# A change to a kernel

A Trainium2 kernel in Tile for eight cores. Each change is traced through the code before it is run; then its result is given, and at the end why.

## The inputs

From the reference program:

~~~python
kernel_name = 'mk_seq_preln_d2_jaxref_r8_228978'
~~~

The reference program's inputs, by name, type and shape, before any split over the cores:

~~~text
L0_attn_x: bfloat16 [8, 512, 128]
L0_attn_Wq: bfloat16 [128, 128]
L0_attn_Wk: bfloat16 [128, 128]
L0_attn_Wv: bfloat16 [128, 128]
L0_attn_Wbeta: bfloat16 [128, 4]
L0_attn_Wo: bfloat16 [128, 128]
L0_attn_g_norm: bfloat16 [32]
L0_ffn_ln1_g: bfloat16 [128]
L0_ffn_ln1_b: bfloat16 [128]
L0_ffn_ln2_g: bfloat16 [128]
L0_ffn_ln2_b: bfloat16 [128]
L0_ffn_wq: bfloat16 [128, 128]
L0_ffn_bq: bfloat16 [128]
L0_ffn_wk: bfloat16 [128, 128]
L0_ffn_bk: bfloat16 [128]
L0_ffn_wv: bfloat16 [128, 128]
L0_ffn_bv: bfloat16 [128]
L0_ffn_wo: bfloat16 [128, 128]
L0_ffn_bo: bfloat16 [128]
L0_ffn_gate_w: bfloat16 [128, 8]
L0_ffn_gate_b: bfloat16 [8]
L0_ffn_w1: bfloat16 [8, 128, 512]
L0_ffn_b1: bfloat16 [8, 512]
L0_ffn_w2: bfloat16 [8, 512, 128]
L0_ffn_b2: bfloat16 [8, 128]
L1_attn_w_qkv: bfloat16 [128, 3072]
L1_attn_w_out: bfloat16 [1024, 128]
L1_attn_b_out: bfloat16 [128]
L1_attn_ln_gamma: bfloat16 [128]
L1_attn_ln_beta: bfloat16 [128]
L1_ffn_w_freq_real: bfloat16 [128, 128]
L1_ffn_w_freq_imag: bfloat16 [128, 128]
L1_ffn_bias: bfloat16 [128]
~~~

## The kernel

This version passes the check below. Parts that the changes do not touch are left out, as marked.

~~~python
import math
import numpy as np
import ml_dtypes
import concourse.tile as tile
import concourse.bass as bass
from concourse import mybir
from concourse.kernels.custom_comms.mesh import tile_mesh_allgather_device
BF = mybir.dt.bfloat16
F32 = mybir.dt.float32
AF = mybir.ActivationFunctionType
OP = mybir.AluOpType
AX = mybir.AxisListType
BIG = -1.0e30
L0_SHIFT = 70.0
L0_LIMIT = 150.0
L1_LIMIT = 76.0
L0_THR = (L0_LIMIT * math.sqrt(8.0)) ** 2
L1_THR = (L1_LIMIT * math.sqrt(32.0) / 128.0) ** 4
def input_shard_spec():
    return {"L0_attn_x": (("core_a", "core_b", "hbm"), None, None)}
def _consts():
    i = np.arange(128)
    cols = {}
    parts = []
    def add(name, a):
        a = np.asarray(a, np.float32).reshape(128, -1)
        cols[name] = (sum(p.shape[1] for p in parts), a.shape[1])
        parts.append(a)
# ... lines 29 to 41 left out
    def addf(name, a):
        a = np.asarray(a, np.float32).reshape(128, -1)
        fcols[name] = (sum(p.shape[1] for p in fparts), a.shape[1])
        fparts.append(a)
# ... lines 46 to 56 left out
def kernel(tc, ins, outs):
    nc = tc.nc
    out = outs[0]
    V, S, G, T, Y = nc.vector, nc.scalar, nc.gpsimd, nc.tensor, nc.sync
# ... lines 61 to 64 left out
    with tc.sbuf_pool(name="w", bufs=1) as wp, tc.sbuf_pool(name="wk", bufs=2) as wk, tc.psum_pool(name="ps", bufs=1) as pp:
        x0 = wp.tile([128, 4, 128], BF, name="x0")
        Y.dma_start(x0[:], ins["L0_attn_x"][0].rearrange("(t p) f -> p t f", p=128))
        wA = wp.tile([128, 388], BF, name="wA")
# ... lines 69 to 72 left out
        cb = wp.tile([128, cbf.shape[1]], BF, name="cb")
        Y.dma_start(cb[:], cbf_d[:, :])
        epst = {}
        for e in (1e-5, 1e-6, 1e-10):
            epst[e] = wp.tile([128, 1], F32, name="eps%d" % len(epst))
            V.memset(epst[e][:], e)
        identt = wp.tile([128, 128], BF, name="identt")
# ... lines 80 to 82 left out
        cfs = wp.tile([128, cf.shape[1]], F32, name="cfs")
        C = lambda n: cb[:, ccol[n][0]:ccol[n][0] + ccol[n][1]]
        CF = lambda n: cfs[:, fcol[n][0]:fcol[n][0] + fcol[n][1]]
        def load(name, shape, src, dt=BF, eng=None):
            t = wp.tile(shape, dt, name=name)
            (eng or Y).dma_start(t[:], src)
            return t
        vecs = ["L0_ffn_ln1_g", "L0_ffn_ln1_b", "L0_ffn_ln2_g", "L0_ffn_ln2_b", "L0_ffn_bq", "L0_ffn_bv"]
        vt = wp.tile([128, 8], BF, name="vt")
        vtf = wp.tile([128, 8], F32, name="vtf")
# ... lines 93 to 102 left out
        rows = wp.tile([128, 4, 128], BF, name="rows")
# ... lines 104 to 108 left out
        WoG = wp.tile([128, 128], BF, name="WoG")
# ... lines 110 to 113 left out
        w1 = load("w1", [128, 8, 512], ins["L0_ffn_w1"].rearrange("e h f -> h e f"))
        w2 = load("w2", [128, 8, 4, 128], ins["L0_ffn_w2"].rearrange("e (c p) h -> p e c h", p=128))
        b1r = load("b1r", [32, 128], ins["L0_ffn_b1"].rearrange("e (c f) -> (e c) f", f=128))
        b2r = wp.tile([40, 128], BF, name="b2r")
# ... lines 118 to 122 left out
        def rep(name, key):
            t = wp.tile([128, 128], BF, name=name)
            Y.dma_start(t[:], ins[key].rearrange("(o f) -> o f", o=1).to_broadcast([128, 128]))
            return t
# ... lines 127 to 130 left out
        def bank(dt=F32, n=512, tag=None):
            bankno[0] += 1
            return pp.tile([128, n], dt, name="bk", tag=tag or ("m", "pva", "m", "pvb")[bankno[0] % 4], bufs=1 if (tag or ("m", "pva", "m", "pvb")[bankno[0] % 4]) != "m" else 2)
        def pair():
            return pp.tile([128, 2, 512], F32, name="pr", tag="sc", bufs=2)
        def row_attention(n, dh, scale, q_of, k_of, mask, v_of, o_of):
            for h in range(n):
                for q in range(4):
                    qm = wk.tile([128, 128], BF, name="sqm", tag="sqm")
# ... lines 140 to 142 left out
                    mx = wk.tile([128, 4], F32, name="smx", tag="smx")
                    V.tensor_reduce(mx[:, 0:1], ps[:], axis=AX.X, op=OP.max)
                    V.tensor_scalar_mul(mx[:, 1:2], mx[:, 0:1], -scale)
                    P = wk.tile([128, 2, 4, 128], BF, name="P", tag="P", bufs=4)[:, 0].rearrange("p a b -> p (a b)")
# ... lines 147 to 151 left out
                    PT_ = wk.tile([128, 2, 4, 128], BF, name="P", tag="P", bufs=4)[:, 0].rearrange("p a b -> p (a b)")
# ... lines 153 to 157 left out
        def flag_reg(cnt, n, name):
            p = bank(tag="m")
            T.matmul(p[0:1, 0:1], lhsT=cnt, rhs=one[0:n, :], start=True, stop=True)
            f = wp.tile([1, 1], mybir.dt.int32, name=name)
            V.tensor_copy(f[:], p[0:1, 0:1])
            return f
        m16 = wp.tile([128, 16], BF, name="m16")
        G.tensor_copy(m16[:], CF("mask16"))
        one = wp.tile([128, 1], BF, name="one")
        G.memset(one[:], 1.0)
        def stats(src, nm):
            st = wk.tile([128, 4, 6], F32, name="st", tag="st")
            mv = wp.tile([128, 4, 2], F32, name="mv" + nm)
            for t in range(4):
                V.bn_stats(st[:, t, :], src[:, t, :])
            for t in range(4):
                V.bn_aggr(mv[:, t, :], st[:, t, :])
            return mv
        def epsc(e):
            return epst[e][:, 0:1]
        def ln(dst, src, eps, scale=1.0):
            S.activation(dst, src, AF.Ln, bias=epsc(eps), scale=scale)
        def mexp(dst):
            S.activation(dst, dst, AF.Exp, scale=-0.5)
        def rsqrt(dst, src, eps, scale=1.0):
            ln(dst, src, eps, scale)
            mexp(dst)
        mv = stats(x0, "a")
        rs = wp.tile([128, 4], F32, name="rsa")
        rsqrt(rs[:], mv[:, :, 1], 1e-5)
        xh = wp.tile([128, 4, 128], BF, name="xh")
        xT = wp.tile([128, 512], BF, name="xT")
# ... lines 190 to 195 left out
        sq = wp.tile([128, 4, 256], BF, name="sq")
        ss = wp.tile([128, 4, 8], F32, name="ss")
# ... lines 198 to 204 left out
        rn = wp.tile([128, 4, 8], F32, name="rn")
        S.activation(rn[:], ss[:], AF.Ln)
        S.activation(rn[:], rn[:], AF.Exp, scale=-0.5)
        be = wp.tile([128, 4, 4], F32, name="be")
# ... lines 209 to 212 left out
        qk = wp.tile([128, 4, 8, 32], BF, name="qk")
        R = wp.tile([128, 4, 2, 4, 32], BF, name="R")
# ... lines 215 to 220 left out
        qT, kT, kbT = [wp.tile([128, 512], BF, name=n) for n in ("qT", "kT", "kbT")]
# ... lines 222 to 226 left out
        Q1 = wp.tile([128, 8, 4, 512], BF, name="Q1")
# ... lines 228 to 232 left out
        XX = wp.tile([128, 2, 2, 8, 32], BF, name="XX")
        L8 = wp.tile([128, 2, 8, 32], BF, name="L8")
        L32 = wp.tile([128, 2, 8, 32], BF, name="L32")
        bcm = lambda m, n: C(m).unsqueeze(1).to_broadcast([128, n, 128])
        bc8 = lambda m: C(m).unsqueeze(1).to_broadcast([128, 8, 32])
        def gram_blocks(lh, rh, evac):
            for hp in range(2):
                pr = pair()
                for t in range(4):
                    for hh in range(2):
                        h = 2 * hp + hh
                        for b in range(4):
                            cs = slice(t * 128 + 32 * b, t * 128 + 32 * b + 32)
                            T.matmul(pr[32 * b:32 * b + 32, hh, t * 32:(t + 1) * 32], lhsT=lh[32 * h:32 * h + 32, cs], rhs=rh[32 * h:32 * h + 32, cs], start=True, stop=True, tile_position=(32 * h, 32 * b))
                ac = wk.tile([128, 8, 32], BF, name="ac", tag="ac", bufs=4)
                S.copy(ac[:].rearrange("p (h t) j -> p h (t j)", h=2), pr[:, :, 0:128])
                evac(hp, ac[:])
        def ev_a(f, a):
            V.tensor_tensor(L8[:, f], a, bc8("m8"), OP.mult)
            G.tensor_tensor(L32[:, f], a, bc8("m32"), OP.mult)
            V.tensor_tensor(XX[:, f, 0], a, bc8("m1"), OP.mult)
            V.tensor_tensor(XX[:, f, 0], XX[:, f, 0], bc8("id"), OP.add)
        def ev_at(f, a):
            V.tensor_tensor(XX[:, f, 1], a, bc8("m1t"), OP.mult)
            V.tensor_tensor(XX[:, f, 1], XX[:, f, 1], bc8("id"), OP.add)
        def gram(lh, rh, evac):
            for hp in range(2):
                pr = pair()
                for t in range(4):
                    for hh in range(2):
                        h = 2 * hp + hh
                        sl = slice(32 * h, 32 * h + 32)
                        T.matmul(pr[:, hh, t * 128:(t + 1) * 128], lhsT=lh[sl, t * 128:(t + 1) * 128], rhs=rh[sl, t * 128:(t + 1) * 128], start=True, stop=True)
                evac(hp, pr[:].rearrange("p h (t j) -> p (h t) j", j=128))
        def diag(out, lhsT, rhs):
            for q in range(8):
                for b in range(4):
                    sl = slice(32 * b, 32 * b + 32)
                    T.matmul(out[sl, q, :], lhsT=lhsT[sl, q, :], rhs=rhs[sl, q, :], start=True, stop=True, tile_position=(32 * b, 32 * b))
# ... lines 272 to 278 left out
        for L, last in ((L8, False), (L32, True)):
            NT = wk.tile([128, 2, 8, 32], BF, name="NT", tag="NT")
# ... lines 281 to 285 left out
            for it in range(2):
                for f in range(2):
                    p = bank()
                    diag(v32(p, 0), NT[:, f], Yc[f])
                    y = wk.tile([128, 8, 32], BF, name="Yh", tag="Yh", bufs=6)
                    V.tensor_tensor(y[:], XX[:, f, 0], v32(p, 0), OP.subtract)
                    Yc[f] = y[:]
            if not last:
                XN = wk.tile([128, 2, 2, 8, 32], BF, name="XN", tag="XN")
            else:
                gram(kbT, kT, lambda hp, p: S.copy(hv(Af, hp), p))
                X32T = wk.tile([128, 2, 8, 32], BF, name="X32T", tag="X32T")
# ... lines 298 to 305 left out
            if not last:
                XX = XN
        pt = bank(BF)
        T.transpose(pt[:, 0:32], b1r[:], ident[0:32, 0:32])
        b1T = wp.tile([128, 32], F32, name="b1T")
        V.tensor_copy(b1T[:], pt[:, 0:32])
        nb = wp.tile([128, 32], F32, name="nb")
        V.tensor_scalar_mul(nb[:], b1T[:], -1.0)
        nbr = wp.tile([128, 32], F32, name="nbr")
        V.tensor_scalar(nbr[:], nb[:], 0.0, -1.0, OP.max, OP.mult)
        RB = wp.tile([128, 8, 4, 40], BF, name="RB")
        RA = wp.tile([128, 4, 4, 40], BF, name="RA")
        nbo = wp.tile([128, 32], F32, name="nbo")
        V.tensor_scalar(nbo[:], b1T[:], 0.0, -1.0, OP.max, OP.mult)
        RBo = wp.tile([128, 8, 40], BF, name="RBo")
# ... lines 321 to 348 left out
        U0 = wp.tile([128, 4, 4, 32], F32, name="U0")
        W = wp.tile([128, 4, 4, 32], BF, name="W")
        WT = wp.tile([128, 4, 128], BF, name="WT")
        Z = Z0
        for it in range(3):
# ... lines 354 to 376 left out
            Z = Zn
# ... lines 378 to 382 left out
        U = wp.tile([128, 4, 128], BF, name="U")
        Sb = wp.tile([128, 4, 128], BF, name="Sb")
# ... lines 385 to 401 left out
        x1, xl = [wp.tile([128, 4, 128], F32, name=n) for n in ("x1", "xl")]
        hnT = wp.tile([128, 512], BF, name="hnT")
        hsum = wp.tile([128, 4], F32, name="hsum")
        osq, on, oT = [wp.tile([128, 4, 128], d, name=n) for n, d in (("osq", F32), ("on", BF), ("oT", BF))]
        oss, r1, v2 = [wp.tile([128, 4, n], F32, name=m) for m, n in (("oss", 4), ("r1", 1), ("v2", 1))]
        mv = wp.tile([128, 4, 2], F32, name="mvb")
        xh2 = wp.tile([128, 4, 128], BF, name="xh2")
        def chunk(t):
            o = po2[t // 2][:, t % 2, 0:128]
            d = {}
            def a0():
                S.activation(osq[:, t], o, AF.Square)
                V.tensor_reduce(oss[:, t], osq[:, t].rearrange("p (g d) -> p g d", d=32), axis=AX.X, op=OP.add)
            def a1():
                rsqrt(oss[:, t], oss[:, t], 1e-5, scale=1.0 / 32)
                V.tensor_tensor(on[:, t].rearrange("p (h d) -> p h d", d=32), o.rearrange("p (g d) -> p g d", d=32), oss[:, t].unsqueeze(2).to_broadcast([128, 4, 32]), OP.mult)
            def a2():
                pt = bank(BF, tag="m")
                T.transpose(pt[:, 0:128], on[:, t], ident)
                S.copy(oT[:, t], pt[:, 0:128])
            def a3():
                py = bank(tag="pvb")
                T.matmul(py[:, 0:128], lhsT=oT[:, t], rhs=WoG[:], start=True, stop=True)
                V.tensor_tensor(x1[:, t], py[:, 0:128], x0[:, t], OP.add)
            def a4():
                st = wk.tile([128, 6], F32, name="st2", tag="st2")
                V.bn_stats(st[:], x1[:, t])
                V.bn_aggr(mv[:, t], st[:])
            def a5():
                ln(v2[:, t], mv[:, t, 1:2], 1e-10, scale=1.0 + 1e-5)
                mexp(v2[:, t])
                V.tensor_scalar(xh2[:, t], x1[:, t], mv[:, t, 0:1], v2[:, t], OP.subtract, OP.mult)
            def a6():
                pt = bank(BF, tag="pva")
                T.transpose(pt[:, 0:128], xh2[:, t], ident)
                S.activation(hnT[:, t * 128:(t + 1) * 128], pt[:, 0:128], AF.Identity, bias=b1c, scale=g1, accum_out=hsum[:, t:t + 1])
# ... lines 438 to 443 left out
        hbar = wp.tile([128, 4], BF, name="hbar")
# ... lines 445 to 447 left out
        kbar = wp.tile([128, 1], F32, name="kbar")
        V.tensor_reduce(kbar[:], pk[:, 0:4], axis=AX.X, op=OP.add)
        KT = wp.tile([128, 512], BF, name="KT")
        QT = wp.tile([128, 512], BF, name="QT")
# ... lines 452 to 457 left out
        n2 = wp.tile([16, 2], F32, name="n2")
        for i, src in enumerate((QT, KT)):
            sq_ = wk.tile([128, 512], BF, name="qs", tag="qs")
# ... lines 461 to 465 left out
        cntb = wp.tile([16, 1], BF, name="cntb")
# ... lines 467 to 472 left out
        Va = wp.tile([128, 4, 16, 9], BF, name="Va")
# ... lines 474 to 479 left out
        bvp = wp.tile([128, 128], BF, name="bvp")
# ... lines 481 to 483 left out
        cb0 = wp.tile([128, 128], BF, name="cb0")
        V.tensor_tensor(cb0[:], pc[:, 0:128], bo_r, OP.add)
        nsh = wp.tile([128, 1], F32, name="nsh")
        G.memset(nsh[:], -L0_SHIFT)
        e0T = wp.tile([128, 128], BF, name="e0T")
# ... lines 489 to 491 left out
        with tc.If(unsafe > 0):
            ob_s = wk.tile([128, 4, 128], BF, name="ob_s", tag="ob_s", bufs=1)
# ... lines 494 to 496 left out
            with tc.For_i(0, 4) as i:
                flat = lambda a: a.rearrange("p o d -> p (o d)")
                obq = wk.tile([128, 128], BF, name="obq", tag="obq")
# ... lines 500 to 502 left out
                oq = wk.tile([128, 128], BF, name="obT", tag="obT")
# ... lines 504 to 513 left out
        ORD = {mybir.EngineType.PE, mybir.EngineType.Activation}
        class Pipe:
            def __init__(self):
                self.todo = []
                self.now = 0
                self.seq = 0
            def later(self, fns, first=1, step=1, pre=False, at=None):
                for i, f in enumerate(fns):
                    self.seq += 1
                    self.todo.append((self.now + (at[i] if at else first + i * step), self.seq, f, pre))
            def due(self, now, pre):
                run = sorted(x for x in self.todo if x[0] <= now and x[3] == pre)
                self.todo = [x for x in self.todo if x not in run]
                for x in run:
                    x[2]()
            def go(self, units, scale, bias):
                scs = {}
                def score(i):
                    if i < len(units):
                        scs[i] = pair()
                        units[i][0](scs[i])
                with tc.manual_schedule(engines=ORD):
                    self.now = -2
                    self.due(-1, False)
                    score(0)
                    score(1)
                    for i, (_, pvf) in enumerate(units):
                        self.now = i
                        P = wk.tile([128, 2, 4, 128], BF, name="P", tag="P", bufs=4)
                        S.activation(P[:].rearrange("p k h q -> p k (h q)"), scs.pop(i)[:], AF.Exp, scale=scale, bias=bias)
                        self.due(i, True)
                        score(i + 2)
                        self.due(i, False)
                        pvf(P)
                    n = len(units)
                    while self.todo:
                        self.now = n
                        self.now = n
                        self.due(n, True)
                        self.due(n, False)
                        n += 1
        yadd = wp.tile([128, 4, 128], F32, name="yadd")
        G.memset(yadd[:], 0.0)
        x2 = wp.tile([128, 4, 128], F32, name="x2")
        x12 = wp.tile([128, 4, 128], F32, name="x12")
        hn2T = wp.tile([128, 512], BF, name="hn2T")
        ohT = wp.tile([128, 512], BF, name="ohT")
        b2f = wp.tile([40, 128], F32, name="b2f")
        b2x = wp.tile([128, 128], BF, name="b2x")
        G.memset(b2x[:], 0.0)
        b2r32 = wp.tile([40, 128], F32, name="b2r32")
        b2y = wp.tile([128, 128], BF, name="b2y")
        G.memset(b2y[:], 0.0)
        wr32, wi32, win, re, imn = [wp.tile([128, 128], F32, name=n) for n in ("wr32", "wi32", "win", "re", "imn")]
# ... lines 568 to 570 left out
        M = wp.tile([128, 128], BF, name="M")
        tr2 = wp.tile([128, 8], F32, name="tr2")
        cntc = wp.tile([32, 1], BF, name="cntc")
        flagc = []
        def const_c(g):
            d = {}
            def f0():
                pg = bank(tag="m")
                for i in range(2):
                    w = wqkv[:, i * 1024 + g * 128:i * 1024 + (g + 1) * 128]
                    T.matmul(pg[:, i * 128:(i + 1) * 128], lhsT=w, rhs=w, start=True, stop=True)
                d["G"] = gg = wk.tile([128, 2, 128], BF, name="gg", tag="gg")
                V.tensor_tensor(gg[:], pg[:, 0:256].rearrange("p (i j) -> p i j", i=2), C("blk").unsqueeze(1).to_broadcast([128, 2, 128]), OP.mult)
            def f1():
                gg = d["G"]
                pg = bank(tag="m")
                for i in range(2):
                    T.matmul(pg[:, i * 128:(i + 1) * 128], lhsT=gg[:, i], rhs=gg[:, 1 - i], start=True, stop=True)
                pt_ = wk.tile([128, 128], F32, name="ptr", tag="ptr")
                V.tensor_copy(pt_[:], pg[:, 128:256])
                V.tensor_tensor(pt_[:], pt_[:], pg[:, 0:128], OP.mult)
                V.tensor_reduce(tr2[:, g:g + 1], pt_[:], axis=AX.X, op=OP.add)
            return [f0, f1]
        def const_flag():
            pg = bank(tag="m")
            T.matmul(pg[0:4, 0:8], lhsT=CF("mask4"), rhs=tr2[:], start=True, stop=True)
            c8 = wk.tile([4, 8], F32, name="c8", tag="c8")
            V.tensor_scalar(c8[:], pg[0:4, 0:8], L1_THR, None, OP.is_gt)
            V.tensor_reduce(cntc[0:4, :], c8[:], axis=AX.X, op=OP.max)
            flagc.append(flag_reg(cntc[0:4, :], 4, "flagc"))
        hold_b = {}
        def const_b2(part):
            def f():
                if part == 0:
                    hold_b["p"] = bank(tag="pvb")
                pt = hold_b["p"]
                e = part
                for c in range(4):
                    o = (e % 2) * 128
                    T.matmul(pt[0:40, o:o + 128], lhsT=RB[:, e, c, :], rhs=w2[:, e, c, :], start=(e == 0 and c == 0), stop=True, skip_group_check=True)
                    if e % 2:
                        T.matmul(pt[0:40, 256:384], lhsT=RA[:, e // 2, c, :], rhs=w2[:, e, c, :], start=False, stop=True, skip_group_check=True)
                if part == 7:
                    V.tensor_tensor(b2r32[:], pt[0:40, 0:128], b2r[:], OP.add)
                    for x, o in ((b2x, 128), (b2y, 256)):
                        V.tensor_tensor(b2f[:], pt[0:40, o:o + 128], b2r32[:], OP.add)
                        V.tensor_copy(x[0:40, :], b2f[:])
                        V.tensor_tensor(x[32:40, :], b2f[32:40, :], x[32:40, :], OP.subtract)
            return f
        def const_m(l0, r0, l1, r1, dst, mul):
            def f():
                pf = bank(tag="m")
                T.matmul(pf[:, 0:128], lhsT=l0[:], rhs=CF(r0), start=True, stop=False)
                T.matmul(pf[:, 0:128], lhsT=l1[:], rhs=CF(r1), start=False, stop=True)
                V.tensor_scalar_mul(dst[:], pf[:, 0:128], mul)
            return f
        pipe = Pipe()
        K1 = wp.tile([128, 8, 512], BF, name="K1")
        V1 = wp.tile([128, 4, 32, 33], BF, name="V1")
        G.memset(V1[:, :, :, 32:33], 1.0)
        def projK(g, eng, lo=0, hi=512):
            p = bank(tag="m")
            T.matmul(p[:, lo:hi], lhsT=wqkv[:, 1024 + g * 128:1024 + (g + 1) * 128], rhs=xcT[:, lo:hi], start=True, stop=True)
            eng(K1[:, g, lo:hi], p[:, lo:hi])
        def projQ(g, eng, lo=0, hi=512, pool=2):
            p = bank(tag="m")
            T.matmul(p[:, lo:hi], lhsT=wqkv[:, g * 128:(g + 1) * 128], rhs=xcT[:, lo:hi], start=True, stop=True)
            qs = wk.tile([128, 512], BF, name="qs", tag="qs")
            eng(qs[:, lo:hi], p[:, lo:hi])
            for h in range(4):
                e = G if h >= pool else V
                e.tensor_scalar(Q1[:, g, h, lo:hi], qs[:, lo:hi], CF("mask4")[:, h:h + 1], 1.0, OP.mult, OP.mult)
        def projV(t, c, eng):
            p = bank(tag="m")
            T.matmul(p[:], lhsT=xcT[:, t * 128:(t + 1) * 128], rhs=wqkv[:, 2048 + c * 512:2048 + (c + 1) * 512], start=True, stop=True)
            eng(V1[:, t, c * 16:(c + 1) * 16, 0:32], p[:].rearrange("p (h d) -> p h d", d=32))
        mine = wp.tile([128, 4, 128], BF, name="mine")
        every = [wp.tile([128, 8, 128], BF, name="every%d" % q) for q in range(4)]
        OT = [wp.tile([128, 8, 128], BF, name="OT%d" % q) for q in range(4)]
        def flushB(q, pv):
            d = {}
            def s0():
                v = pv[:, 0:144].rearrange("p (h d) -> p h d", d=9)
                rc = wk.tile([128, 16], F32, name="rc", tag="rc")
                V.reciprocal(rc[:], v[:, :, 8])
                ob = wk.tile([128, 128], BF, name="ob", tag="ob")
                V.tensor_tensor(ob[:].rearrange("p (h d) -> p h d", d=8), v[:, :, 0:8], rc[:].unsqueeze(2).to_broadcast([128, 16, 8]), OP.mult)
                d["ob"] = ob
            def s1():
                pt = bank(BF, tag="m")
                T.transpose(pt[:, 0:128], d["ob"][:], ident)
                obT = wk.tile([128, 128], BF, name="obT", tag="obT")
                V.tensor_copy(obT[:], pt[:, 0:128])
                d["obT"] = obT
            def s2():
                p = bank(tag="m")
                T.matmul(p[:, 0:128], lhsT=d["obT"][:], rhs=wo[:], start=True, stop=False)
                T.matmul(p[:, 0:128], lhsT=e0T[:], rhs=cb0[:], start=False, stop=True)
                V.tensor_tensor(x2[:, q, :], p[:, 0:128], xl[:, q, :], OP.add)
                st = wk.tile([128, 6], F32, name="st2", tag="st2")
                d["mv"] = mv = wk.tile([128, 2], F32, name="mv2", tag="mv2")
                V.bn_stats(st[:], x2[:, q, :])
                V.bn_aggr(mv[:], st[:])
                G.tensor_tensor(x12[:, q, :], x1[:, q, :], x2[:, q, :], OP.add)
            def s3a():
                d["r"] = wk.tile([128, 1], F32, name="r2", tag="r2")
                ln(d["r"][:], d["mv"][:, 1:2], 1e-5)
            def s3():
                r = d["r"]
                mexp(r[:])
                xn = wk.tile([128, 128], BF, name="xn", tag="xn")
                V.tensor_scalar(xn[:], x2[:, q, :], d["mv"][:, 0:1], r[:, 0:1], OP.subtract, OP.mult)
                d["xn"] = xn
            def s4():
                pt = bank(BF, tag="m")
                T.transpose(pt[:, 0:128], d["xn"][:], ident)
                V.tensor_scalar(hn2T[:, q * 128:(q + 1) * 128], pt[:, 0:128], g2, b2c, OP.mult, OP.add)
            def s5():
                pl = bank(tag="m")
                T.matmul(pl[:, 0:8], lhsT=hn2T[:, q * 128:(q + 1) * 128], rhs=gw[:], start=True, stop=False)
                T.matmul(pl[:, 0:8], lhsT=e0T[:], rhs=gb_r, start=False, stop=True)
                lg = wk.tile([128, 8], F32, name="lg", tag="lg")
                V.tensor_copy(lg[:], pl[:, 0:8])
                mx = wk.tile([128, 8], F32, name="mx", tag="mx")
                ix = wk.tile([128, 8], mybir.dt.uint32, name="ix", tag="ix")
                ixf = wk.tile([128, 1], F32, name="ixf", tag="ixf")
                V.max(mx[:], lg[:])
                V.max_index(ix[:], mx[:], lg[:])
                V.tensor_copy(ixf[:], ix[:, 0:1])
                oh = wk.tile([128, 128], BF, name="oh", tag="oh")
                V.tensor_scalar(oh[:], CF("slot"), ixf[:, 0:1], None, OP.is_equal)
                d["oh"] = oh
            def s6():
                HM[q] = hm = wk.tile([128, 8, 128], BF, name="hm", tag="hm")
                for eh in range(2):
                    pt = bank(tag="m")
                    for e in range(4):
                        T.matmul(pt[:, e * 128:(e + 1) * 128], lhsT=d["oh"][:, 4 * eh + e:4 * eh + e + 1].to_broadcast([128, 128]), rhs=ident, start=True, stop=True)
                    V.tensor_tensor(hm[:, 4 * eh:4 * eh + 4, :], pt[:].rearrange("p (e t) -> p e t", e=4), hn2T[:, q * 128:(q + 1) * 128].unsqueeze(1).to_broadcast([128, 4, 128]), OP.mult)
            def s7():
                pt = bank(BF, tag="m")
                T.transpose(pt[:, 0:128], d["oh"][:], ident)
                V.tensor_copy(ohT[:, q * 128:(q + 1) * 128], pt[:, 0:128])
            return [s0, s1, s2, s3a, s3, s4, s5, s6, s7]
        HM = {}
        PY = {}
        x3 = wp.tile([128, 4, 128], F32, name="x3")
        xc = wp.tile([128, 4, 128], BF, name="xc")
        xcT = wp.tile([128, 512], BF, name="xcT")
        def moe(q):
            mds = {}
            def step(e):
                def f():
                    if e < 8:
                        pm = bank(tag="m")
                        for c in range(4):
                            T.matmul(pm[:, c * 128:(c + 1) * 128], lhsT=w1[:, e, c * 128:(c + 1) * 128], rhs=HM[q][:, e, :], start=True, stop=True)
                        mds[e] = md = wk.tile([128, 4, 128], BF, name="md", tag="md", bufs=4)
                        V.tensor_tensor(md[:], pm[:].rearrange("p (c t) -> p c t", c=4), nb[:, 4 * e:4 * e + 4].unsqueeze(2).to_broadcast([128, 4, 128]), OP.max)
                    if e == 2:
                        PY[q] = PY[0] if q else bank(tag="pvb")
                    if e > 1:
                        o = q * 128
                        for c in range(4):
                            T.matmul(PY[q][:, o:o + 128], lhsT=mds[e - 2][:, c, :], rhs=w2[:, e - 2, c, :], start=(e == 2 and c == 0 and q == 0), stop=False, skip_group_check=True)
                        if e == 9:
                            T.matmul(PY[q][:, o:o + 128], lhsT=ohT[:, q * 128:(q + 1) * 128], rhs=b2x[:], start=False, stop=True, skip_group_check=True)
                return f
            return [step(e) for e in range(10)]
        def moe2(q):
            mds = {}
            def step(k):
                def f():
                    if k < 4:
                        pms = (bank(tag="m"), pair()[:, 0, :])
                        md = mds[k] = [wk.tile([128, 4, 128], BF, name="md%d" % x, tag="md%d" % x, bufs=2) for x in range(2)]
                        for x in range(2):
                            for c in range(4):
                                T.matmul(pms[x][:, c * 128:(c + 1) * 128], lhsT=w1[:, 2 * k + x, c * 128:(c + 1) * 128], rhs=HM[q][:, 2 * k + x, :], start=True, stop=True)
                        V.tensor_tensor(md[0][:], pms[0][:].rearrange("p (c t) -> p c t", c=4), nb[:, 8 * k:8 * k + 4].unsqueeze(2).to_broadcast([128, 4, 128]), OP.max)
                        for c in range(4):
                            S.activation(md[1][:, c, :], pms[1][:, c * 128:(c + 1) * 128], AF.Relu, bias=b1T[:, 8 * k + 4 + c:8 * k + 5 + c])
                    if k == 1:
                        PY[q] = bank(tag=("pva", "pvb")[q - 2])
                    if k > 0:
                        for x in range(2):
                            for c in range(4):
                                T.matmul(PY[q][:, 0:128], lhsT=mds[k - 1][x][:, c, :], rhs=w2[:, 2 * k - 2 + x, c, :], start=(k == 1 and x == 0 and c == 0), stop=False, skip_group_check=True)
                        if k == 4:
                            T.matmul(PY[q][:, 0:128], lhsT=ohT[:, q * 128:(q + 1) * 128], rhs=b2y[:], start=False, stop=True, skip_group_check=True)
                return f
            return [step(k) for k in range(5)]
        def after_moe(q):
            d = {}
            def s0():
                o = q * 128 if q < 2 else 0
                V.tensor_tensor(x3[:, q, :], PY[q][:, o:o + 128], x12[:, q, :], OP.add)
                st = wk.tile([128, 6], F32, name="st5", tag="st5")
                d["mv"] = mv = wk.tile([128, 2], F32, name="mv5", tag="mv5", bufs=4)
                V.bn_stats(st[:], x3[:, q, :])
                V.bn_aggr(mv[:], st[:])
            def s1a():
                d["r"] = wk.tile([128, 1], F32, name="r5", tag="r5", bufs=4)
                ln(d["r"][:], d["mv"][:, 1:2], 1e-5)
            def s1():
                r = d["r"]
                mexp(r[:])
                V.tensor_scalar(xc[:, q, :], x3[:, q, :], d["mv"][:, 0:1], r[:, 0:1], OP.subtract, OP.mult)
            def s2():
                pt = bank(BF, tag="m")
                T.transpose(pt[:, 0:128], xc[:, q, :], ident)
                V.tensor_copy(xcT[:, q * 128:(q + 1) * 128], pt[:, 0:128])
            return [s0, s1a, s1, s2]
        units = []
        for q in range(4):
            hold = {}
            for g in range(4):
                for hf in range(2):
                    def sc_(sc, q=q, g=g, hf=hf):
                        for kk in range(2):
                            kt = 2 * hf + kk
                            T.matmul(sc[:, kk, :], lhsT=KT[:, kt * 128:(kt + 1) * 128], rhs=Qm[:, 4 * g:4 * g + 4, q * 128:(q + 1) * 128], start=True, stop=True)
                    def pv_f(P, q=q, g=g, hf=hf, hold=hold):
                        if g == 0 and hf == 0:
                            hold["pv"] = bank(tag="pva")
                        pv = hold["pv"]
                        for kk in range(2):
                            for h in range(4):
                                o = (4 * g + h) * 9
                                T.matmul(pv[:, o:o + 9], lhsT=P[:, kk, h, :], rhs=Va[:, 2 * hf + kk, 4 * g + h, :], start=(g == 0 and hf == 0 and kk == 0 and h == 0), stop=True, skip_group_check=True)
                        if g == 3 and hf == 1:
                            pipe.later(flushB(q, pv), at=(1, 2, 3, 4, 5, 6, 7, 8, 9) if q < 3 else (1, 2, 3, 4, 4, 5, 6, 7, 8))
                            if q < 2:
                                pipe.later(moe(q), first=9, pre=True)
                            elif q == 2:
                                pipe.later(moe2(q), first=10)
                                pipe.later(after_moe(0), first=14)
                                pipe.later(after_moe(1), first=15)
                                pipe.later(after_moe(2), first=17)
                            else:
                                pipe.later(moe2(q), first=8)
                                pipe.later([lambda: projK(0, S.copy, 0, 384), lambda: projQ(0, V.tensor_copy, 0, 384, pool=3)], at=(12, 12))
                                pipe.later(after_moe(3), first=13)
                                pipe.later([lambda t=t: projV(t, 0, (S.copy, V.tensor_copy)[t % 2]) for t in range(3)], at=(13, 13, 14))
                    units.append((sc_, pv_f))
        for g in range(8):
            pipe.later(const_c(g), first=2 * g + 1)
        pipe.later([const_flag], first=18)
        pipe.later([const_b2(i) for i in range(8)], first=2, step=2)
        pipe.later([const_m(wr32, "cos", wi32, "sin", re, 1.0), const_m(win, "sin", wi32, "cos", imn, -1.0), const_m(re, "cos", imn, "sin", M, 1.0 / 128)], first=19, step=2)
        pipe.go(units, 1.0 / math.sqrt(8.0), nsh[:, 0:1])
        pipe = Pipe()
        def flushC(qs_, gs, pv):
            d = {}
            n = len(qs_) * len(gs) * 4
            def s0():
                v = pv[:, 0:n * 33].rearrange("p (h d) -> p h d", d=33)
                rc = wk.tile([128, n], F32, name="rc1", tag="rc1")
                V.reciprocal(rc[:], v[:, :, 32])
                ob = wk.tile([128, n // 4, 128], BF, name="ob1", tag="ob1", bufs=3)
                V.tensor_tensor(ob[:].rearrange("p a (h d) -> p (a h) d", d=32), v[:, :, 0:32], rc[:].unsqueeze(2).to_broadcast([128, n, 32]), OP.mult)
                d["ob"] = ob
            def s1():
                pt = bank(BF, tag="m")
                i = 0
                for q in qs_:
                    for g in gs:
                        T.transpose(pt[:, i * 128:(i + 1) * 128], d["ob"][:, i, :], ident)
                        i += 1
                i = 0
                for q in qs_:
                    V.tensor_copy(OT[q][:, gs[0]:gs[0] + len(gs), :], pt[:, i * 128:(i + len(gs)) * 128].rearrange("p (g q) -> p g q", q=128))
                    i += len(gs)
            return [s0, s1]
        def norm_a(src, d, nm):
            st = wk.tile([128, 6], F32, name="st3", tag="st3")
            d[nm] = mv = wk.tile([128, 2], F32, name="mv3", tag="mv3", bufs=4)
            V.bn_stats(st[:], src)
            V.bn_aggr(mv[:], st[:])
        def norm_l(eps, d, nm):
            d[nm + "r"] = wk.tile([128, 1], F32, name="r4", tag="r4", bufs=4)
            ln(d[nm + "r"][:], d[nm][:, 1:2], eps)
        def norm_b(dst, src, d, nm):
            r = d[nm + "r"]
            mexp(r[:])
            V.tensor_scalar(dst, src, d[nm][:, 0:1], r[:, 0:1], OP.subtract, OP.mult)
        def finish(q):
            d = {}
            def s0():
                d["y"] = y = wk.tile([128, 128], F32, name="y", tag="y")
                py = bank(tag="m")
                for g in range(8):
                    T.matmul(py[:, 0:128], lhsT=OT[q][:, g, :], rhs=wout[:, g, :], start=(g == 0), stop=False)
                T.matmul(py[:, 0:128], lhsT=e0T[:], rhs=bout_r, start=False, stop=True)
                V.tensor_tensor(y[:], py[:, 0:128], yadd[:, q, :], OP.add)
                norm_a(y[:], d, "a")
            def s1():
                yn = wk.tile([128, 128], F32, name="yn", tag="yn")
                norm_b(yn[:], d["y"][:], d, "a")
                V.tensor_tensor(yn[:], yn[:], gam[:], OP.mult)
                x4 = wk.tile([128, 128], F32, name="x4", tag="x4")
                V.tensor_tensor(x4[:], yn[:], x3b[:, q, :], OP.add)
                d["x4"] = x4
                norm_a(x4[:], d, "b")
            def s2():
                xn = wk.tile([128, 128], BF, name="xn4", tag="xn4")
                norm_b(xn[:], d["x4"][:], d, "b")
                d["xn"] = xn
            def s3():
                pt = bank(BF, tag="m")
                T.transpose(pt[:, 0:128], d["xn"][:], ident)
                d["xnT"] = xnT = wk.tile([128, 128], BF, name="xnT", tag="xnT")
                V.tensor_copy(xnT[:], pt[:, 0:128])
            def s4():
                pz = bank(tag="m")
                T.matmul(pz[:, 0:128], lhsT=d["xnT"][:], rhs=M[:], start=True, stop=False)
                T.matmul(pz[:, 0:128], lhsT=e0T[:], rhs=bf_r, start=False, stop=True)
                V.tensor_tensor(mine[:, q, :], pz[:, 0:128], d["x4"][:], OP.add)
                with tc.collective(replica_groups=[list(range(8))], shared_outs=[every[q][:]], sems=1) as cc:
                    (recv,) = cc.sems
                    cc.remote_dma_broadcast_einops(every[q][:], mine[:, q, :], remote_sem=recv, repeat="R p f -> S p R f")
                    cc.wait_inc(recv, 16, acquire=[every[q][:]])
                Y.dma_start(out[:, q * 128:(q + 1) * 128, :].rearrange("r p f -> p r f"), every[q][:])
            return [s0, lambda: norm_l(1e-6, d, "a"), s1, lambda: norm_l(1e-5, d, "b"), s2, s3, s4]
        unsafe = nc.values_load(flagc[0][0:1, 0:1], min_val=0, max_val=4)
        with tc.If(unsafe > 0):
            with tc.For_i(0, 8) as i:
# ... lines 898 to 904 left out
                V.tensor_copy(V1[:, :, 0:4, 0:32], p[:].rearrange("p (t h d) -> p t h d", t=4, d=32))
                row_attention(4, 32, 32.0 ** -0.5, lambda h, q: Q1[:, 0, 0, q * 128:(q + 1) * 128], lambda h: K1[:, 0, :], lambda h: CF("mask4")[:, h:h + 1],
                              lambda kt, h: V1[:, kt, h, 0:32], lambda h, q: OT[q][:, 0, h * 32:h * 32 + 32])
                for q in range(4):
                    pt = bank(BF, tag="m")
                    T.transpose(pt[:, 0:128], OT[q][:, 0, :], ident)
                    oq = wk.tile([128, 128], BF, name="obT", tag="obT")
                    V.tensor_copy(oq[:], pt[:, 0:128])
                    py = bank(tag="pva")
                    T.matmul(py[:, 0:128], lhsT=oq[:], rhs=wout[:, bass.ds(i, 1), :].rearrange("p o d -> p (o d)"), start=True, stop=True)
                    V.tensor_tensor(yadd[:, q, :], yadd[:, q, :], py[:, 0:128], OP.add)
# ... lines 916 to 918 left out
            V.memset(V1[:, :, :, 0:32], 0.0)
        projK(0, S.copy, 384, 512)
        projV(3, 0, V.tensor_copy)
        projQ(0, S.copy, 384, 512)
        x3b = wp.tile([128, 4, 128], F32, name="x3b")
        for q in range(4):
# ... lines 925 to 927 left out
        for g in range(8):
            hold = {}
            for kt in range(4):
                def sc_(sc, g=g, kt=kt):
                    for j in range(2):
                        T.matmul(sc[:, j, :], lhsT=K1[:, g, kt * 128:(kt + 1) * 128], rhs=Q1[:, g, :, j * 128:(j + 1) * 128], start=True, stop=True)
                def pv_f(P, g=g, kt=kt, hold=hold):
                    if kt == 0:
                        hold["pv"] = bank(tag=("pva", "pvb")[g % 2])
                    pv = hold["pv"]
                    for j in range(2):
                        for h in range(4):
                            o = (j * 4 + h) * 33
                            T.matmul(pv[:, o:o + 33], lhsT=P[:, j, h, :], rhs=V1[:, kt, 4 * g + h, :], start=(kt == 0 and j == 0 and h == 0), stop=True, skip_group_check=True)
                    if kt == 0 and g == 0:
                        projK(1, vcp)
                        projQ(1, vcp)
                    if kt == 2 and g < 6:
                        projQ(g + 2, vcp)
                    if kt == 3 and g < 6:
                        projK(g + 2, vcp)
                    if g in (1, 2) and kt < 2:
                        projV(2 * (g - 1) + kt, 1, vcp)
                    if kt == 3:
                        pipe.later(flushC((0, 1), (g,), pv), step=2)
                        if g == 7:
                            pipe.later(finish(0), first=5, step=2)
                            pipe.later(finish(1), first=8, step=2)
                units.append((sc_, pv_f))
        for q in (2, 3):
            hold = {}
            for g in range(8):
                for hf in range(2):
                    def sc_(sc, q=q, g=g, hf=hf):
                        for kk in range(2):
                            kt = 2 * hf + kk
                            T.matmul(sc[:, kk, :], lhsT=K1[:, g, kt * 128:(kt + 1) * 128], rhs=Q1[:, g, :, q * 128:(q + 1) * 128], start=True, stop=True)
                    def pv_f(P, q=q, g=g, hf=hf, hold=hold):
                        if g % 2 == 0 and hf == 0:
                            hold["pv"] = bank(tag=("pva", "pvb")[(g // 2) % 2])
                        pv = hold["pv"]
                        for kk in range(2):
                            for h in range(4):
                                o = ((g % 2) * 4 + h) * 33
                                T.matmul(pv[:, o:o + 33], lhsT=P[:, kk, h, :], rhs=V1[:, 2 * hf + kk, 4 * g + h, :], start=(g % 2 == 0 and hf == 0 and kk == 0 and h == 0), stop=True, skip_group_check=True)
                        if g % 2 == 1 and hf == 1:
                            pipe.later(flushC((q,), (g - 1, g), pv), step=2)
                            if g == 7:
                                pipe.later(finish(q), first=5, step=2)
                    units.append((sc_, pv_f))
        pipe.go(units, 32.0 ** -0.5, 0.0)
~~~

## The check

Each version is built for the chip and then run in the instruction-level simulator with its race detector on. The run must end, and the outputs must be finite and agree with the reference within bounds. A version can fail by a data race, a semaphore race, a deadlock, NaN or inf, wrong values, a read of memory that it has not written, or a refusal by the build. The simulator fills memory that was never written with NaN and refuses most reads of bytes that still belong to an earlier tile. Tile gives a tile its slot at its first write; tiles of one tag take their slots in the order in which the code first writes them, while other ready work may be reordered; a deadlock over slots is found when the kernel is built.

## Change 1, to the kernel above

~~~diff
--- before.py
+++ after.py
@@ -717,26 +717,30 @@
         x3 = wp.tile([128, 4, 128], F32, name="x3")
         xc = wp.tile([128, 4, 128], BF, name="xc")
         xcT = wp.tile([128, 512], BF, name="xcT")
+        PO = (0, 0, 128, 128)
         def moe(q):
             mds = {}
-            def step(e):
+            def first(e):
                 def f():
-                    if e < 8:
-                        pm = bank(tag="m")
-                        for c in range(4):
-                            T.matmul(pm[:, c * 128:(c + 1) * 128], lhsT=w1[:, e, c * 128:(c + 1) * 128], rhs=HM[q][:, e, :], start=True, stop=True)
-                        mds[e] = md = wk.tile([128, 4, 128], BF, name="md", tag="md", bufs=4)
-                        V.tensor_tensor(md[:], pm[:].rearrange("p (c t) -> p c t", c=4), nb[:, 4 * e:4 * e + 4].unsqueeze(2).to_broadcast([128, 4, 128]), OP.max)
-                    if e == 2:
-                        PY[q] = PY[0] if q else bank(tag="pvb")
-                    if e > 1:
-                        o = q * 128
-                        for c in range(4):
-                            T.matmul(PY[q][:, o:o + 128], lhsT=mds[e - 2][:, c, :], rhs=w2[:, e - 2, c, :], start=(e == 2 and c == 0 and q == 0), stop=False, skip_group_check=True)
-                        if e == 9:
-                            T.matmul(PY[q][:, o:o + 128], lhsT=ohT[:, q * 128:(q + 1) * 128], rhs=b2x[:], start=False, stop=True, skip_group_check=True)
+                    pm = bank(tag="m")
+                    for c in range(4):
+                        T.matmul(pm[:, c * 128:(c + 1) * 128], lhsT=w1[:, e, c * 128:(c + 1) * 128], rhs=HM[q][:, e, :], start=True, stop=True)
+                    mds[e] = md = wk.tile([128, 4, 128], BF, name="md", tag="md", bufs=3)
+                    V.tensor_tensor(md[:], pm[:].rearrange("p (c t) -> p c t", c=4), nb[:, 4 * e:4 * e + 4].unsqueeze(2).to_broadcast([128, 4, 128]), OP.max)
                 return f
-            return [step(e) for e in range(10)]
+            def second(e):
+                def f():
+                    if e == 0:
+                        PY[q] = bank(tag="pvb")
+                    for c in range(4):
+                        T.matmul(PY[q][:, 0:128], lhsT=mds[e][:, c, :], rhs=w2[:, e, c, :], start=(e == 0 and c == 0), stop=False, skip_group_check=True)
+                    if e == 7:
+                        T.matmul(PY[q][:, 0:128], lhsT=ohT[:, q * 128:(q + 1) * 128], rhs=b2x[:], start=False, stop=True, skip_group_check=True)
+                return f
+            steps = [first(0)]
+            for e in range(8):
+                steps += ([first(e + 1)] if e < 7 else []) + [second(e)]
+            return steps
         def moe2(q):
             mds = {}
             def step(k):
@@ -751,19 +755,19 @@
                         for c in range(4):
                             S.activation(md[1][:, c, :], pms[1][:, c * 128:(c + 1) * 128], AF.Relu, bias=b1T[:, 8 * k + 4 + c:8 * k + 5 + c])
                     if k == 1:
-                        PY[q] = bank(tag=("pva", "pvb")[q - 2])
+                        PY[q] = bank(tag="pva") if q == 1 else PY[q - 2]
                     if k > 0:
                         for x in range(2):
                             for c in range(4):
-                                T.matmul(PY[q][:, 0:128], lhsT=mds[k - 1][x][:, c, :], rhs=w2[:, 2 * k - 2 + x, c, :], start=(k == 1 and x == 0 and c == 0), stop=False, skip_group_check=True)
+                                T.matmul(PY[q][:, PO[q]:PO[q] + 128], lhsT=mds[k - 1][x][:, c, :], rhs=w2[:, 2 * k - 2 + x, c, :], start=(q == 1 and k == 1 and x == 0 and c == 0), stop=False, skip_group_check=True)
                         if k == 4:
-                            T.matmul(PY[q][:, 0:128], lhsT=ohT[:, q * 128:(q + 1) * 128], rhs=b2y[:], start=False, stop=True, skip_group_check=True)
+                            T.matmul(PY[q][:, PO[q]:PO[q] + 128], lhsT=ohT[:, q * 128:(q + 1) * 128], rhs=b2y[:], start=False, stop=True, skip_group_check=True)
                 return f
             return [step(k) for k in range(5)]
         def after_moe(q):
             d = {}
             def s0():
-                o = q * 128 if q < 2 else 0
+                o = PO[q]
                 V.tensor_tensor(x3[:, q, :], PY[q][:, o:o + 128], x12[:, q, :], OP.add)
                 st = wk.tile([128, 6], F32, name="st5", tag="st5")
                 d["mv"] = mv = wk.tile([128, 2], F32, name="mv5", tag="mv5", bufs=4)
@@ -799,25 +803,25 @@
                                 o = (4 * g + h) * 9
                                 T.matmul(pv[:, o:o + 9], lhsT=P[:, kk, h, :], rhs=Va[:, 2 * hf + kk, 4 * g + h, :], start=(g == 0 and hf == 0 and kk == 0 and h == 0), stop=True, skip_group_check=True)
                         if g == 3 and hf == 1:
-                            pipe.later(flushB(q, pv), at=(1, 2, 3, 4, 5, 6, 7, 8, 9) if q < 3 else (1, 2, 3, 4, 4, 5, 6, 7, 8))
-                            if q < 2:
-                                pipe.later(moe(q), first=9, pre=True)
+                            pipe.later(flushB(q, pv), at=(1, 2, 3, 5, 6, 8, 9, 11, 12) if q < 3 else (1, 2, 3, 4, 5, 6, 7, 9, 10))
+                            if q == 0:
+                                pipe.later(moe(q), first=12)
                             elif q == 2:
-                                pipe.later(moe2(q), first=10)
-                                pipe.later(after_moe(0), first=14)
-                                pipe.later(after_moe(1), first=15)
-                                pipe.later(after_moe(2), first=17)
-                            else:
-                                pipe.later(moe2(q), first=8)
-                                pipe.later([lambda: projK(0, S.copy, 0, 384), lambda: projQ(0, V.tensor_copy, 0, 384, pool=3)], at=(12, 12))
-                                pipe.later(after_moe(3), first=13)
-                                pipe.later([lambda t=t: projV(t, 0, (S.copy, V.tensor_copy)[t % 2]) for t in range(3)], at=(13, 13, 14))
+                                pipe.later(moe2(1), first=9)
+                                pipe.later(moe2(2), first=14)
+                                pipe.later(after_moe(0), first=16)
+                                pipe.later(after_moe(1), first=17)
+                                pipe.later(after_moe(2), first=19)
+                            elif q == 3:
+                                pipe.later(moe2(q), first=11)
+                                pipe.later([lambda: projK(0, S.copy, 0, 384), lambda: projQ(0, V.tensor_copy, 0, 384, pool=3)], at=(16, 16))
+                                pipe.later(after_moe(3), first=16)
+                                pipe.later([lambda t=t: projV(t, 0, (S.copy, V.tensor_copy)[t % 2]) for t in range(3)], at=(17, 17, 18))
                     units.append((sc_, pv_f))
         for g in range(8):
             pipe.later(const_c(g), first=2 * g + 1)
         pipe.later([const_flag], first=18)
         pipe.later([const_b2(i) for i in range(8)], first=2, step=2)
-        pipe.later([const_m(wr32, "cos", wi32, "sin", re, 1.0), const_m(win, "sin", wi32, "cos", imn, -1.0), const_m(re, "cos", imn, "sin", M, 1.0 / 128)], first=19, step=2)
         pipe.go(units, 1.0 / math.sqrt(8.0), nsh[:, 0:1])
         pipe = Pipe()
         def flushC(qs_, gs, pv):
@@ -975,4 +979,5 @@
                             if g == 7:
                                 pipe.later(finish(q), first=5, step=2)
                     units.append((sc_, pv_f))
+        pipe.later([const_m(wr32, "cos", wi32, "sin", re, 1.0), const_m(win, "sin", wi32, "cos", imn, -1.0), const_m(re, "cos", imn, "sin", M, 1.0 / 128)], first=38, step=3)
         pipe.go(units, 32.0 ** -0.5, 0.0)
~~~

### Trace

1. The hunks, in order.
 - `PO = (0, 0, 128, 128)` is new: column offsets for `PY`.
 - `moe(q)` is split into `first(e)` (bank "m", tag "md", bufs 4 to 3) and `second(e)` (tag "pvb", columns 0:128, `ohT`, `b2x`), giving 16 steps.
 - `moe2`: `PY[1]` takes "pva". `PY[2]` and `PY[3]` alias `PY[0]` and `PY[1]` at columns 128:256, and `start` is set only for q == 1.
 - `after_moe` reads at `PO[q]`.
 - The offsets of `flushB`, `moe`, `moe2`, `after_moe` and `projK/Q/V` change. Chunk q=1 now goes through `moe2`.
 - The three `const_m` calls move to the second `Pipe`, at 38, 41 and 44.

2. Clock of the first `go`. Each q covers eight units, so `later` is called at now = 7, 15, 23, 31. The `flushB` times (s0,s1,s2,s3a,s3,s4,s5,s6,s7) are:
 - q0: 8,9,10,12,13,15,16,18,19.
 - q1: 16,17,18,20,21,23,24,26,27.
 - q2: 24,25,26,28,29,31,32,34,35.
 - q3: 32,33,34,35,36,37,38,40,41.

 All `at` tuples have nine entries for nine functions; the `projK/Q` tuple has two and the `projV` tuple three.

3. Clock of the experts.
 - `moe(0)`: `steps` is first0, first1, second0, first2, second1, ..., first7, second6, second7, at 19 to 34. So second0 is at 21, first7 at 32, second7 at 34.
 - `moe2(1)` runs at 32 to 36, `moe2(2)` at 37 to 41, `moe2(3)` at 42 to 46.
 - `after_moe` s0 comes at 39, 40, 42 and 47 for q 0 to 3, each after the last step of its chunk (34, 36, 41, 46).

 The drain loop `while self.todo` continues to n = 50, so nothing is dropped.

4. Is every operand produced first? `HM[0]` is built at 18 and first read at 19; `HM[1]` 26 and 32; `HM[2]` 34 and 37; `HM[3]` 40 and 42. `ohT` is written at 19, 27, 35, 41 and read at 34, 36, 41, 46. `b2x` and `b2y` are finished by `const_b2` part 7 at 16. All in order.

5. Could tag "hm" with two slots deadlock? The third tile, `HM[2]` at 34, needs `HM[0]` free; its last reader is first7 at 32. `HM[3]` at 40 needs `HM[1]`, last read by `moe2(1)` k=3 at 35. Neither wait points forward in the PE order that `manual_schedule` keeps.

6. Is bufs=3 for "md" enough? At first(e+1) the live tiles are e and e+1, and second(e) follows. For e=0: md0 at 19, md1 at 20, md0 read at 21, md2 at 22. At the end md7 is written at 32 while md6 awaits 33. At most two are live. Tags "md0" and "md1" hold k and k-1 within their two slots, and one chunk ends before the next begins. "oh" lives s5 to s7 (16–19, 24–27, 32–35, 38–41), "xn" s3 to s4, "mv2" s2 to s3; none overlaps its successor.

7. Slot of "pvb". `const_b2` takes it at 2 and its last reads are issued at 16. `PY[0]` first writes at 21 and lives until `after_moe(2)` s0 at 42. No other request for "pvb" falls in that span; the stage C units come in the second `go`.

8. Slot of "pva". The q=3 `pv` is allocated at unit 24, written to unit 31, and read by `flushB(3)` s0 at 32. `moe2(1)` k=1 asks for "pva" at 33, after that. `PY[1]` lives until 47. Units ended at 31, so no attention tile wants the bank meanwhile. One line earlier, k=0 at 32 calls `pair()`: the "sc" pairs of units 30 and 31 are freed by their Exp activations, and `score(i + 2)` no longer allocates.

9. The accumulation bits. `PY[0]`: `start=(e == 0 and c == 0)` at 21 clears the bits of the whole 2 KiB bank on all four quadrants, as the Trainium skill states on the PSUM page. Writes up to 34 set only columns 0:128. `moe2(2)` at 38 writes columns 128:256 with start False: bits clear, so the first matmul overwrites and the rest add. It writes nothing to columns 0:128, so they keep their sum. `PY[1]`: start at 33 (q == 1, k == 1), columns 0:128 up to 36; `moe2(3)` from 43 uses 128:256, again with clear bits. Had `start` stayed true for q=3 it would still not hurt the already-read sum; it is false anyway.

10. New overlap: does `after_moe(0)` s0 at 39 read columns 0:128 of a bank that `moe2(2)` is writing at 38 to 41? Yes, in the same bank and quadrants, which the PSUM page calls a collision if simultaneous. Both go through one tile, `PY[2] = PY[0]`, and Tile serializes a same-bank pair of two engines within a tensor: the read waits for k=2's matmuls (lower sequence number at 39), and k=3's matmuls at 40 wait for the read. k=2 does not depend on the read, so there is no cycle. Reading while the group at 128:256 is still open touches only the closed columns, and the skill says a synchronised read mid-group is allowed. The matmuls carry `skip_group_check=True`.

11. Correction terms for q=1. `moe2` takes even experts as max(x, nb) and odd ones as Relu with `b1T`, so it needs `b2y`, which it uses; `moe(0)` uses max for all and `b2x`. `nb[:, 8k:8k+4]` is expert 2k, `b1T[:, 8k+4+c]` expert 2k+1. Consistent. Chunk q=1 merely rounds differently.

12. `xcT` readers. `after_moe` s2 writes columns at 42, 43, 45 and 50. `projK/Q` over 0:384 run at 47 and `projV` t=0..2 at 48, 48, 49: after 45. Columns 384:512 are used by the calls after `go`.

13. `const_m`. The new `pipe` has now=0, so `re` is at 38, `imn` at 41, `M` at 44, in data order. Stage C's q 0 and 1 end at unit 31, so `finish(0)` begins at 36 and its s4 at 36+12 = 48 reads `M`; `finish(1)` s4 is at 51. `M` exists by then. Each call takes one "m" bank and evacuates it in the same function. The loads of `wr32`, `wi32` and `win` lie in left-out lines 568–570 and are not moved. A use of `M` in other left-out lines cannot be judged; the only printed use is in s4.

14. Weighing: no fault emerged. The riskiest new access is the VectorE read of `PY[0]` at 39 amid PE writes to its other half; it is closed by the alias `PY[q - 2]`, which keeps both on one tracked tile. The version is expected to pass.

Verdict before the run: it passes the check (chance of passing: 88 in 100).

### Result

The version passed the check.

## Why change 1 passed

A near version read memory that it had not written, or went out of bounds:

~~~text
concourse.bass_interp.WorkerFailure: Worker process crashed during simulation: 1 (exit code 1), 2 (exit code 1), 3 (exit code 1), 4 (exit code 1), 5 (exit code 1), 6 (exit code 1), 7 (exit code 1), 8 (exit code 1)
Worker 1 raised RuntimeError: Attempt to read data for sbuf tensor xcT_1698 (id: 161) accessed memory that's partially uninitialized
(The other workers' errors are in this exception's `raised`, and on stderr.)
~~~

From that version to this one:

~~~diff
--- before.py
+++ after.py
@@ -812,10 +812,10 @@
                                 pipe.later(after_moe(0), first=16)
                                 pipe.later(after_moe(1), first=17)
-                                pipe.later(after_moe(2), first=21)
+                                pipe.later(after_moe(2), first=19)
                             elif q == 3:
                                 pipe.later(moe2(q), first=11)
-                                pipe.later([lambda: projK(0, S.copy, 0, 384), lambda: projQ(0, V.tensor_copy, 0, 384, pool=3)], at=(15, 15))
+                                pipe.later([lambda: projK(0, S.copy, 0, 384), lambda: projQ(0, V.tensor_copy, 0, 384, pool=3)], at=(16, 16))
                                 pipe.later(after_moe(3), first=16)
-                                pipe.later([lambda t=t: projV(t, 0, (S.copy, V.tensor_copy)[t % 2]) for t in range(3)], at=(16, 16, 17))
+                                pipe.later([lambda t=t: projV(t, 0, (S.copy, V.tensor_copy)[t % 2]) for t in range(3)], at=(17, 17, 18))
                     units.append((sc_, pv_f))
         for g in range(8):
~~~

The near version broke at `xcT`, which the drain steps of the first `go` fill and read. Its columns 256:384 are written only by s2 of `after_moe(2)`, and `projK(0, S.copy, 0, 384)` reads 0:384. Both go into `Pipe.todo`, and `due` runs entries by time and then by sequence number, so the tick at which each is queued plus its offset sets the order in which the code issues them. In the code as printed, nothing makes a read wait for a write that is issued after it.

Here `after_moe(2)` is queued at now = 23 with `first=19`, so its s2 falls at 23 + 19 + 3 = 45. `projK` and `projQ` are queued at now = 31 with `at=(16, 16)`, so they run at 47. `projV` runs at 48, 48 and 49. The other two blocks land at 42 and 43. All 384 columns are therefore written first.

In the near version `first=21` puts s2 at 47, while `at=(15, 15)` puts `projK` and `projQ` at 46. The read came one tick before the write of 256:384, which fits the message: `xcT_1698` "accessed memory that's partially uninitialized". The message names the tensor, not the reader; `projK` is likely, being queued first at 46. The deciding rule is the checker's, seen in the message, and the order comes from the code. A chip was not run.

The trace in hindsight. The forecast was right. Step 12 decides it: s2 at 42, 43, 45 and 50 against reads at 47, 48, 48 and 49, all of which recount correctly. Step 14 ranked the `PY[0]` read at 39 as the riskiest access, whereas the near version broke at `xcT`, which step 12 had closed. Step 11 rests partly on the left-out filling of `RA` and `RB`, and step 13 assumes that `units` is emptied before the second `go`, in lines not printed. The pass settles, in the build and the simulator, the doubts about accumulation without `start` on the shared banks, the "pva" and "pvb" slots, and `M` being ready for `finish`.

To carry over. When offsets in a hand-made step queue change, compute the absolute time of the last writer of every column range and of each reader that spans several ranges, and require the writer to be issued first.
